# A change to a kernel

A Trainium2 kernel in raw Bass. Each change is traced through the code before it is run; then its result is given, and at the end why.

## The inputs

From the reference program:

~~~python
kernel_name = 'mk_adaln_d1_jaxref_r8_e2c904'
~~~

The reference program's inputs, by name, type and shape:

~~~text
L0_attn_x: float32 [4, 512, 256]
L0_attn_Wq: float32 [128, 256]
L0_attn_Wk: float32 [128, 256]
L0_attn_Wv: float32 [256, 256]
L0_attn_Wg: float32 [256, 256]
L0_attn_Wo: float32 [256, 256]
L0_attn_gnorm_w: float32 [64]
L0_ffn_W1: float32 [1024, 256]
L0_ffn_W2: float32 [256, 1024]
L0_ffn_W3: float32 [1024, 256]
L0_c: float32 [4, 256]
L0_wmod: float32 [256, 1536]
~~~

## The kernel

This version passes the check below. Parts that the changes do not touch are left out, as marked.

~~~python
from contextlib import ExitStack
import numpy as np
import concourse.bass as bass
from concourse import mybir
P = 128
B, N, D = 4, 512, 256
HEADS, DK, DV = 4, 32, 64
HID = 1024
TILES = N // P
KC = D // P
QK = 2 * HEADS * DK
VG = 2 * HEADS * DV
HB = HID // P
PIECES = 4
PW = HID // PIECES
EPS = 1e-5
MIN_GATE = 0.25
SA, CA, GA, SB, CB, GB = range(6)
F32 = mybir.dt.float32
F32R = mybir.dt.float32r
ALU = mybir.AluOpType
ACT = mybir.ActivationFunctionType
AX = mybir.AxisListType
C_IDENT, C_CAUSAL, C_HADAMARD, C_BLOCKS, C_END = 0, P, 2 * P, 3 * P, 3 * P + HEADS * DV
class Signal:
    def __init__(self, sem, per):
        self.sem, self.per = sem, per
    def after(self, batch, k):
        return batch * self.per + k
def steps(text):
    return [(w[0], int(w[1])) for w in text.split()]
FIRST = steps("M0 R0 T0 X0 P0 P1 G0 P2 P3 J0 Q0 X1 S0 K0 J1 X2 S1 O0 K1 J2 X3 S2 O1 K2 R1 S3 O2 X4 O3 V0 N0 R2 Y0 "
              "W0 H0 W1 R3 L0")
STEADY = steps("T0 U0 P0 U1 P1 D0 P2 U2 P3 D1 Q0 U3 S0 K0 D2 S1 O0 U4 K1 D3 S2 O1 U5 K2 S3 D4 O2 U6 O3 D5 N0 U7 "
               "Y0 D6 W0 W1 D7 L0 F0")
LAST = steps("U0 U1 D0 U2 D1 U3 D2 U4 D3 U5 D4 U6 D5 U7 D6 D7 F0")
class Signal:
    def __init__(self, sem, per):
        self.sem, self.per = sem, per
    def after(self, batch, k):
        return batch * self.per + k
def adaln_block_kernel(nc, x, c_t, w_qkvg, w_o, gnorm, w13, w2, wmod, consts, select, cos, sin, out):
    with ExitStack() as ctx:
        def sb(name, shape, dt=F32, scope=ctx):
            return scope.enter_context(nc.sbuf_tensor(name, shape, dt))
        def bank(name):
            return ctx.enter_context(nc.psum_tensor(name, [P, 512], F32))
        def sem(name, per=0):
            return Signal(ctx.enter_context(nc.semaphore(name)), per)
        xres = sb("xres", [P, B, TILES, D])
        mod_cols = sb("mod_cols", [P, B, 4, KC])
        gates = sb("gates", [P, B, 2, D])
        cst = sb("cst", [P, C_END])
        ident, causal = cst[:, C_IDENT:C_IDENT + P], cst[:, C_CAUSAL:C_CAUSAL + P]
        hadamard, blocks = cst[:, C_HADAMARD:C_HADAMARD + P], cst[:, C_BLOCKS:C_END]
        had_r = sb("had_r", [P, P], F32R)
        cos_sb, sin_sb = sb("cos_sb", [P, TILES, QK]), sb("sin_sb", [P, TILES, QK])
        gnorm_in, gnorm_sb = sb("gnorm_in", [P, DV]), sb("gnorm_sb", [P, DV])
        mhalf = sb("mhalf", [P, TILES * HEADS])
        eps_ln, eps_rms = sb("eps_ln", [P, TILES]), sb("eps_rms", [P, TILES * HEADS])
        c_sb, sc_sb = sb("c_sb", [P, KC, B]), sb("sc_sb", [P, KC, B])
        mv1 = sb("mv1", [P, B, TILES, 2])
        ve1, rs1 = sb("ve1", [P, B, TILES]), sb("rs1", [P, B, TILES])
# ... lines 64 to 68 left out
        mod_cur = sb("mod_cur", [P, 4, KC])
        mv2, ve2, rs2 = sb("mv2", [P, TILES, 2]), sb("ve2", [P, TILES]), sb("rs2", [P, TILES])
        xn = sb("xn", [P, TILES, D])
        h32 = sb("h32", [P, KC, N])
        p32 = h32[:, :, :].rearrange("p k (h i) -> p k h i", h=HEADS)
        h1_hi, h1_lo = sb("h1_hi", [P, KC, N], F32R), sb("h1_lo", [P, KC, N], F32R)
# ... lines 75 to 86 left out
        ss, vo, rso = (sb(n, [P, TILES, HEADS]) for n in ("ss", "vo", "rso"))
        tmp = sb("tmp", [P, 2, D])
# ... lines 89 to 105 left out
        h2_hi, h2_lo = sb("h2_hi", [P, KC, N], F32R), sb("h2_lo", [P, KC, N], F32R)
        silu1, hid32 = sb("silu1", [P, 2, N]), sb("hid32", [P, 2, N])
        hid_hi, hid_lo = sb("hid_hi", [P, 2, N], F32R), sb("hid_lo", [P, 2, N], F32R)
        pa, pb, pc, pstate = bank("pa"), bank("pb"), bank("pc"), bank("pstate")
        pu1, pu3, pacc0, pacc1 = bank("pu1"), bank("pu3"), bank("pacc0"), bank("pacc1")
        pvg, po, pacc, pffn = (pb, pc), (pa, pb), (pacc0, pacc1), (pu1, pu3, pacc0, pacc1)
        in_x0, in_xr, in_c, in_cst, in_mod1, in_mod2, in_wqkvg, in_wo, in_w2, in_cos, in_sin, in_gn, in_sel = (
            sem("in_" + n) for n in "x0 xr c cst mod1 mod2 wqkvg wo w2 cos sin gn sel".split())
        in_w13 = [sem(f"in_w13_{i}") for i in range(PIECES)]
        a_sc, a_gn, a_wqkvg, d_wqkvg, a_wo, d_wo_lo, a_w13, d_w13 = (
            sem(n) for n in "a_sc a_gn a_wqkvg d_wqkvg a_wo d_wo_lo a_w13 d_w13".split())
        t_cols1, t_cols2, t_rows, t_gates, d_cols1, d_cols2, d_rows, a_gates = (
            sem(n) for n in "t_cols1 t_cols2 t_rows t_gates d_cols1 d_cols2 d_rows a_gates".split())
        d_st1, d_mv1, p_ve1, p_rs1, p_mhalf, p_zero = (
            sem(n) for n in "d_st1 d_mv1 p_ve1 p_rs1 p_mhalf p_zero".split())
        p_fly, a_had, a_fly, d_fly, t_had, a_w2, d_w2 = (
            sem(n) for n in "p_fly a_had a_fly d_fly t_had a_w2 d_w2".split())
        d_cur, d_cur2, d_xn1, d_qb, a_qb, a_k, p_k, p_vo, p_rso, d_y = (
            sem(n, 1) for n in "d_cur d_cur2 d_xn1 d_qb a_qb a_k p_k p_vo p_rso d_y".split())
        t_xn1, d_h1, a_h1, p_h1, t_qkt, a_qkt, d_qkt = (
            sem(n, 2) for n in "t_xn1 d_h1 a_h1 p_h1 t_qkt a_qkt d_qkt".split())
        t_qk, t_vg, d_rope, p_rope, a_vg, d_vlo, p_gg = (
            sem(n, TILES) for n in "t_qk t_vg d_rope p_rope a_vg d_vlo p_gg".split())
        t_s, d_p, a_p, p_p, t_o, a_sq, d_y0, d_ss = (
            sem(n, TILES) for n in "t_s d_p a_p p_p t_o a_sq d_y0 d_ss".split())
        t_kv, d_s, a_s, p_s = (sem(n, TILES - 1) for n in "t_kv d_s a_s p_s".split())
        t_yt, a_yt, d_yt, t_wo, d_wo, d_x1, d_st2, d_mv2, p_ve2, p_rs2, d_xn2, t_xn2, d_h2, a_h2, p_h2 = (
            sem(n, 2) for n in
            "t_yt a_yt d_yt t_wo d_wo d_x1 d_st2 d_mv2 p_ve2 p_rs2 d_xn2 t_xn2 d_h2 a_h2 p_h2".split())
        t_u1, t_u3, a_silu, d_hid, a_hid, p_hid, t_d = (
            sem(n, HB) for n in "t_u1 t_u3 a_silu d_hid a_hid p_hid t_d".split())
        d_fin, d_out, stored = sem("d_fin", 2), sem("d_out", 2), sem("stored", 16)
        def run(engine, step):
            for kind, k in FIRST:
                step(kind, k, 0, None)
            with engine.Fori(1, B) as b:
                for kind, k in STEADY:
                    step(kind, k, b, b - 1)
            for kind, k in LAST:
                step(kind, k, None, B - 1)
# ... lines 146 to 167 left out
            def store(f):
                sp.wait_ge(d_out.sem, d_out.after(f, 2))
                sp.dma_start(out[f].rearrange("(t p) d -> p t d", p=P), xres[:, f]).then_inc(stored.sem, 16)
# ... lines 171 to 175 left out
        def _(pe):
            def three(ps, parts, start=True, stop=True):
                ops = [(a, c) for (ah, al), (ch, cl) in parts for a, c in ((ah, ch), (ah, cl), (al, ch))]
                for n, (a, c) in enumerate(ops):
                    mm = pe.matmul(ps, a, c, start=start and n == 0, stop=stop and n == len(ops) - 1,
                                   skip_group_check=True)
                return mm
            def columns(parts, at, done):
                for part in parts:
                    for h in range(KC):
                        col = part * D + h * P
                        for kc in range(KC):
                            mm = pe.matmul(pu1[:, at:at + B], wmod_sb[:, kc, col:col + P], sc_sb[:, kc, :],
                                           start=(kc == 0), stop=(kc == KC - 1))
                        at += B
                mm.then_inc(done.sem, 1)
            def step(kind, k, b, f):
                first = b == 0 if isinstance(b, int) else False
                if kind == "M":
                    pe.wait_ge(in_mod1.sem, 16)
                    pe.wait_ge(a_sc.sem, 1)
                    columns((SA, CA), 0, t_cols1)
                elif kind == "G":
                    pe.wait_ge(in_mod2.sem, 16)
                    pe.wait_ge(in_sel.sem, 16)
                    pe.wait_ge(d_cols1.sem, 1)
                    columns((SB, CB), 2 * KC * B, t_cols2)
                    for n, part in enumerate((GA, GB)):
                        for kc in range(KC):
                            mm = pe.matmul(pu3[0:B, n * D:(n + 1) * D], sc_sb[:, kc, :],
                                           wmod_sb[:, kc, part * D:(part + 1) * D],
                                           start=(kc == 0), stop=(kc == KC - 1))
                    mm.then_inc(t_rows.sem, 1)
                    pe.wait_ge(d_rows.sem, 4)
                    for n in range(B):
                        pe.matmul(pffn[n][:, :], sel_sb[:, n, :], gate_row,
                                  start=True, stop=True).then_inc(t_gates.sem, 1)
                elif kind == "T":
                    if first:
                        pe.wait_ge(in_cst.sem, 16)
                    pe.wait_ge(d_xn1.sem, d_xn1.after(b, 1))
                    for kc in range(KC):
                        for t in range(TILES):
                            mm = pe.transpose((pa, pb)[kc][:, t * P:(t + 1) * P],
                                              xn[:, t, kc * P:(kc + 1) * P], ident)
                        mm.then_inc(t_xn1.sem, 1)
                elif kind == "P":
                    if k == 0:
                        pe.wait_ge(p_h1.sem, p_h1.after(b, KC))
                        if first:
                            pe.wait_ge(d_wqkvg.sem, 1)
                    else:
# ... lines 228 to 261 left out
                elif kind == "O":
# ... lines 263 to 269 left out
                    for h in range(HEADS):
                        cols = slice(h * DV, (h + 1) * DV)
                        mm = three(po[k % 2][:, cols], [((p_hi[:, k % 2, h], p_lo[:, k % 2, h]),
                                                         (v_hi[:, k, cols], v_lo[:, k, cols]))],
                                   start=(k == 0 and h == 0), stop=(h == HEADS - 1))
                    mm.then_inc(t_o.sem, 1)
                elif kind == "Y":
                    pe.wait_ge(d_y.sem, d_y.after(b, 1))
                    for kc in range(KC):
                        for t in range(TILES):
                            mm = pe.transpose((pa, pb)[kc][:, t * P:(t + 1) * P],
                                              xn[:, t, kc * P:(kc + 1) * P], ident)
                        mm.then_inc(t_yt.sem, 1)
                elif kind == "W":
                    if k == 0:
                        pe.wait_ge(d_yt.sem, d_yt.after(b, KC))
                        if first:
                            pe.wait_ge(d_wo_lo.sem, 1)
                    for j in range(2):
                        tok = slice((2 * k + j) * P, (2 * k + j + 1) * P)
                        mm = three((pc, pa)[k][:, j * D:(j + 1) * D],
                                   [((h1_hi[:, kc, tok], h1_lo[:, kc, tok]), (wo_hi[:, kc], wo_lo[:, kc]))
                                    for kc in range(KC)])
                    mm.then_inc(t_wo.sem, 1)
                elif kind == "L":
                    pe.wait_ge(d_xn2.sem, d_xn2.after(b, 2))
                    for kc in range(KC):
                        for t in range(TILES):
                            mm = pe.transpose((pb, pc)[kc][:, t * P:(t + 1) * P],
                                              xn[:, t, kc * P:(kc + 1) * P], ident)
                        mm.then_inc(t_xn2.sem, 1)
                elif kind == "H":
                    pe.wait_ge(a_gates.sem, B)
# ... lines 303 to 306 left out
                                  ).then_inc(t_had.sem, 1)
                elif kind == "U":
                    if k == 0:
                        pe.wait_ge(p_h2.sem, p_h2.after(f, KC))
                        pe.wait_ge(d_w2.sem, len(pffn))
                        pe.wait_ge(d_w13.sem, PIECES)
                    piece, col = divmod(k * P, PW)
# ... lines 314 to 332 left out
        def _(dve):
            def step(kind, k, b, f):
                first = b == 0 if isinstance(b, int) else False
                if kind == "R":
# ... lines 337 to 339 left out
                    for t in range(TILES):
                        ins = dve.bn_stats(stats1[:, t, :], xres[:, k, t])
                    ins.then_inc(d_st1.sem, 1)
                    dve.wait_ge(d_st1.sem, k + 1)
                    for t in range(TILES):
                        ins = dve.bn_aggr(mv1[:, k, t], stats1[:, t, :])
                    ins.then_inc(d_mv1.sem, 1)
                elif kind == "M":
                    dve.wait_ge(t_cols1.sem, 1)
                    for n, add in ((0, 0.0), (1, 1.0)):
                        ins = dve.tensor_scalar(mod_cols[:, :, n, :], pu1[:, n * KC * B:(n + 1) * KC * B].rearrange(
                            "p (h b) -> p b h", b=B), add, None, ALU.add)
                    ins.then_inc(d_cols1.sem, 1)
                elif kind == "G":
                    dve.wait_ge(t_cols2.sem, 1)
                    for n, add in ((2, 0.0), (3, 1.0)):
                        ins = dve.tensor_scalar(mod_cols[:, :, n, :], pu1[:, n * KC * B:(n + 1) * KC * B].rearrange(
                            "p (h b) -> p b h", b=B), add, None, ALU.add)
                    ins.then_inc(d_cols2.sem, 1)
                    dve.wait_ge(t_rows.sem, 1)
                    dve.tensor_scalar(gate_row, pu3[0:B, :], 0.0, 2.0, ALU.is_ge, ALU.mult
                                      ).then_inc(d_rows.sem, 1)
                    dve.wait_ge(d_rows.sem, 1)
                    dve.scalar_tensor_tensor(out=gate_size, in0=gate_row, scalar=-1.0, in1=pu3[0:B, :],
                                             op0=ALU.add, op1=ALU.mult).then_inc(d_rows.sem, 1)
                    dve.wait_ge(d_rows.sem, 2)
                    dve.tensor_scalar(gate_size, gate_size, MIN_GATE, None, ALU.max).then_inc(d_rows.sem, 1)
# ... lines 367 to 392 left out
                elif kind == "T":
                    dve.wait_ge(p_rs1.sem, 1 if first else B)
                    if not first:
                        dve.wait_ge(d_mv1.sem, B)
                    dve.wait_ge(d_cols1.sem, 1)
                    dve.tensor_copy(mod_cur[:, 0:2], mod_cols[:, b, 0:2])
                    dve.tensor_copy(rs_cur[:], rs1[:, b])
                    dve.tensor_copy(mv_cur[:], mv1[:, b]).then_inc(d_cur.sem, 1)
                    dve.wait_ge(d_cur.sem, d_cur.after(b, 1))
                    for t in range(TILES):
                        ins = dve.tensor_scalar(xn[:, t], xres[:, b, t], mv_cur[:, t, 0:1], rs_cur[:, t:t + 1],
                                                ALU.subtract, ALU.mult)
                    ins.then_inc(d_xn1.sem, 1)
                    if not first:
                        dve.wait_ge(p_h2.sem, p_h2.after(b - 1, 2))
                    for kc in range(KC):
                        dve.wait_ge(t_xn1.sem, t_xn1.after(b, kc + 1))
                        dve.tensor_scalar(h32[:, kc], (pa, pb)[kc][:, :], mod_cur[:, 1, kc:kc + 1],
                                          mod_cur[:, 0, kc:kc + 1], ALU.mult, ALU.add).then_inc(d_h1.sem, 1)
                elif kind == "P":
                    if first and k == 0:
                        dve.wait_ge(in_cos.sem, 16)
                        dve.wait_ge(in_sin.sem, 16)
# ... lines 416 to 444 left out
                elif kind == "K":
                    dve.wait_ge(t_kv.sem, t_kv.after(b, k + 1))
                    if k:
                        dve.wait_ge(p_s.sem, p_s.after(b, k))
                    dve.tensor_tensor(s32[:], pstate[:, 0:HEADS * DV], blocks, ALU.mult).then_inc(d_s.sem, 1)
                elif kind == "O":
                    dve.wait_ge(a_sq.sem, a_sq.after(b, k + 1))
                    dve.wait_ge(p_gg.sem, p_gg.after(b, k + 1))
                    dve.tensor_tensor(xn[:, k], po[k % 2][:, 0:D], gg[:, k], ALU.mult).then_inc(d_y0.sem, 1)
                    dve.reduce_sum(ss[:, k], sq[:, k % 2].rearrange("p (h v) -> p h v", h=HEADS), AX.X
                                   ).then_inc(d_ss.sem, 1)
                elif kind == "N":
                    dve.wait_ge(p_rso.sem, p_rso.after(b, 1))
                    dve.wait_ge(d_y0.sem, d_y0.after(b, TILES))
                    y = xn[:].rearrange("p t (h v) -> p (t h) v", h=HEADS)
                    dve.tensor_tensor(y, y, rso[:].rearrange("p t h -> p (t h)").unsqueeze(2).to_broadcast(
                        [P, TILES * HEADS, DV]), ALU.mult).then_inc(d_y.sem, 1)
                elif kind == "Y":
                    for kc in range(KC):
                        dve.wait_ge(a_yt.sem, a_yt.after(b, kc + 1))
                        dve.tensor_tensor(h1_lo[:, kc], (pa, pb)[kc][:, :], h1_hi[:, kc].bitcast(F32),
                                          ALU.subtract).then_inc(d_yt.sem, 1)
                elif kind == "W":
                    dve.wait_ge(t_wo.sem, t_wo.after(b, k + 1))
                    if first and k == 0:
                        dve.wait_ge(a_gates.sem, B)
                    pair = slice(2 * k, 2 * k + 2)
                    dve.tensor_tensor(tmp[:], (pc, pa)[k][:, :].rearrange("p (t d) -> p t d", t=2),
                                      gates[:, b, 0].unsqueeze(1).to_broadcast([P, 2, D]), ALU.mult
                                      ).then_inc(d_wo.sem, 1)
                    dve.wait_ge(d_wo.sem, d_wo.after(b, k + 1))
                    dve.tensor_tensor(x1[:, pair], xres[:, b, pair], tmp[:], ALU.add).then_inc(d_x1.sem, 1)
                    dve.wait_ge(d_x1.sem, d_x1.after(b, k + 1))
                    for t in (2 * k, 2 * k + 1):
                        ins = dve.bn_stats(stats[:, t, :], x1[:, t])
                    ins.then_inc(d_st2.sem, 1)
                    dve.wait_ge(d_st2.sem, d_st2.after(b, k + 1))
                    dve.tensor_scalar(xres[:, b, pair], x1[:, pair], 1.0, None, ALU.mult)
                    for t in (2 * k, 2 * k + 1):
                        ins = dve.bn_aggr(mv2[:, t], stats[:, t, :])
                    ins.then_inc(d_mv2.sem, 1)
                elif kind == "L":
                    if first:
                        dve.wait_ge(d_cols2.sem, 1)
                    dve.tensor_copy(mod_cur[:, 2:4], mod_cols[:, b, 2:4]).then_inc(d_cur2.sem, 1)
                    for n in range(2):
                        dve.wait_ge(p_rs2.sem, p_rs2.after(b, n + 1))
                        for t in (2 * n, 2 * n + 1):
                            ins = dve.tensor_scalar(xn[:, t], x1[:, t], mv2[:, t, 0:1], rs2[:, t:t + 1],
                                                    ALU.subtract, ALU.mult)
                        ins.then_inc(d_xn2.sem, 1)
                    dve.wait_ge(d_cur2.sem, d_cur2.after(b, 1))
                    for kc in range(KC):
                        dve.wait_ge(t_xn2.sem, t_xn2.after(b, kc + 1))
                        dve.tensor_scalar(h32[:, kc], (pb, pc)[kc][:, :], mod_cur[:, 3, kc:kc + 1],
                                          mod_cur[:, 2, kc:kc + 1], ALU.mult, ALU.add).then_inc(d_h2.sem, 1)
                elif kind == "U":
                    dve.wait_ge(t_u3.sem, t_u3.after(f, k + 1))
                    dve.wait_ge(a_silu.sem, a_silu.after(f, k + 1))
                    if k >= 2:
# ... lines 505 to 521 left out
        def _(act):
# ... lines 523 to 526 left out
            def step(kind, k, b, f):
                first = b == 0 if isinstance(b, int) else False
                if kind == "X" and k == 0:
                    act.wait_ge(in_wqkvg.sem, 16)
                    act.activation(wqkvg_hi[:], stage_qkvg[:], ACT.Copy).then_inc(a_wqkvg.sem, 1)
                    act.wait_ge(in_cst.sem, 16)
                    act.activation(had_r[:], hadamard, ACT.Copy).then_inc(a_had.sem, 1)
                elif kind == "X":
                    if k == 1:
                        act.wait_ge(in_wo.sem, 16)
                        act.activation(wo_hi[:], stage_wo[:], ACT.Copy).then_inc(a_wo.sem, 1)
                    act.wait_ge(in_w13[k - 1].sem, 16)
                    act.activation(w13_hi[:, k - 1], stage_13[:, (k - 1) % 2], ACT.Copy).then_inc(a_w13.sem, 1)
                elif kind == "G":
                    for n in range(B):
                        act.wait_ge(t_gates.sem, n + 1)
                        act.activation(gates[:, n].rearrange("p g d -> p (g d)"), pffn[n][:, :], ACT.Copy
                                       ).then_inc(a_gates.sem, 1)
                elif kind == "V":
                    act.wait_ge(p_fly.sem, 3)
                    act.activation(w2_hi[:], fly1[:], ACT.Copy).then_inc(a_fly.sem, 1)
                elif kind == "H":
                    act.wait_ge(t_had.sem, len(pffn))
                    for n, ps in enumerate(pffn):
                        act.activation(w2_hi[:, 2 * n:2 * n + 2, :], ps[:, :].rearrange("p (n d) -> p n d", n=2),
                                       ACT.Copy, scale=HID ** -0.5).then_inc(a_w2.sem, 1)
                elif kind == "T":
                    for kc in range(KC):
# ... lines 555 to 576 left out
                elif kind == "S":
                    act.wait_ge(d_p.sem, d_p.after(b, k + 1))
                    act.activation(p_hi[:, k % 2], p32[:, k % 2], ACT.Copy).then_inc(a_p.sem, 1)
                elif kind == "K":
                    act.wait_ge(d_s.sem, d_s.after(b, k + 1))
                    act.activation(s_hi[:, k % 2], s32[:], ACT.Copy).then_inc(a_s.sem, 1)
                elif kind == "O":
                    act.wait_ge(t_o.sem, t_o.after(b, k + 1))
                    if k >= 2:
                        act.wait_ge(d_ss.sem, d_ss.after(b, k - 1))
                    act.activation(sq[:, k % 2], po[k % 2][:, 0:D], ACT.Square).then_inc(a_sq.sem, 1)
                elif kind == "Y":
                    for kc in range(KC):
                        act.wait_ge(t_yt.sem, t_yt.after(b, kc + 1))
                        act.activation(h1_hi[:, kc], (pa, pb)[kc][:, :], ACT.Copy).then_inc(a_yt.sem, 1)
                elif kind == "L":
                    for kc in range(KC):
                        act.wait_ge(d_h2.sem, d_h2.after(b, kc + 1))
                        act.activation(h2_hi[:, kc], h32[:, kc], ACT.Copy).then_inc(a_h2.sem, 1)
                elif kind == "U":
                    act.wait_ge(t_u1.sem, t_u1.after(f, k + 1))
                    if k >= 2:
                        act.wait_ge(d_hid.sem, d_hid.after(f, k - 1))
                    act.activation(silu1[:, k % 2], pu1[:, :], ACT.Silu).then_inc(a_silu.sem, 1)
                    act.wait_ge(d_hid.sem, d_hid.after(f, k + 1))
                    if k >= 2:
# ... lines 603 to 606 left out
        def _(pool):
            pool.memset(eps_ln[:], EPS).then_inc(p_mhalf.sem, 1)
            pool.memset(eps_rms[:], DV * EPS).then_inc(p_mhalf.sem, 1)
            pool.memset(mhalf[:], -0.5).then_inc(p_mhalf.sem, 1)
            def step(kind, k, b, f):
                first = b == 0 if isinstance(b, int) else False
                if kind == "R":
                    pool.wait_ge(p_mhalf.sem, 3)
                    pool.wait_ge(d_mv1.sem, k + 1)
                    pool.tensor_tensor(ve1[:, k], mv1[:, k, :, 1], eps_ln[:], ALU.add).then_inc(p_ve1.sem, 1)
                    pool.wait_ge(p_ve1.sem, k + 1)
                    pool.tensor_tensor(rs1[:, k], ve1[:, k], mhalf[:, 0:TILES], ALU.pow).then_inc(p_rs1.sem, 1)
                elif kind == "G":
                    pool.wait_ge(t_rows.sem, 1)
                    pool.wait_ge(d_wqkvg.sem, 1)
                    pool.memset(qb_hi[:].bitcast(F32), 0.0).then_inc(p_zero.sem, 1)
# ... lines 623 to 630 left out
                    pool.tensor_tensor(dst[:, :, 0], src[:, :, 0], src[:, :, 1], ALU.add)
                    pool.tensor_tensor(dst[:, :, 1], src[:, :, 0], src[:, :, 1], ALU.subtract
                                       ).then_inc(p_fly.sem, 1)
                elif kind == "T":
                    for kc in range(KC):
                        pool.wait_ge(a_h1.sem, a_h1.after(b, kc + 1))
                        pool.tensor_tensor(h1_lo[:, kc], h32[:, kc], h1_hi[:, kc].bitcast(F32), ALU.subtract
                                           ).then_inc(p_h1.sem, 1)
                elif kind == "P":
                    pool.wait_ge(d_rope.sem, d_rope.after(b, k + 1))
                    pool.tensor_tensor(qk[:, k], rope_a[:, k % 2], rope_b[:, k % 2], ALU.add
# ... lines 642 to 649 left out
                elif kind == "Q":
                    pool.wait_ge(a_k.sem, a_k.after(b, 1))
                    pool.tensor_tensor(k_lo[:], qk[:, :, P:2 * P], k_hi[:].bitcast(F32), ALU.subtract
                                       ).then_inc(p_k.sem, 1)
                elif kind == "S":
                    pool.wait_ge(a_p.sem, a_p.after(b, k + 1))
# ... lines 656 to 659 left out
                    pool.tensor_tensor(s_lo[:, k % 2], s32[:], s_hi[:, k % 2].bitcast(F32), ALU.subtract
                                       ).then_inc(p_s.sem, 1)
                elif kind == "N":
                    pool.wait_ge(d_ss.sem, d_ss.after(b, TILES))
                    pool.tensor_tensor(vo[:].rearrange("p t h -> p (t h)"), ss[:].rearrange("p t h -> p (t h)"),
                                       eps_rms[:], ALU.add).then_inc(p_vo.sem, 1)
                    pool.wait_ge(p_vo.sem, p_vo.after(b, 1))
                    pool.tensor_tensor(rso[:].rearrange("p t h -> p (t h)"), vo[:].rearrange("p t h -> p (t h)"),
                                       mhalf[:], ALU.pow).then_inc(p_rso.sem, 1)
                elif kind == "W":
                    pair = slice(2 * k, 2 * k + 2)
                    pool.wait_ge(d_mv2.sem, d_mv2.after(b, k + 1))
                    pool.tensor_tensor(ve2[:, pair], mv2[:, pair, 1], eps_ln[:, 0:2], ALU.add).then_inc(p_ve2.sem, 1)
                    pool.wait_ge(p_ve2.sem, p_ve2.after(b, k + 1))
                    pool.tensor_tensor(rs2[:, pair], ve2[:, pair], mhalf[:, 0:2], ALU.pow).then_inc(p_rs2.sem, 1)
                elif kind == "L":
                    for kc in range(KC):
                        pool.wait_ge(a_h2.sem, a_h2.after(b, kc + 1))
                        pool.tensor_tensor(h2_lo[:, kc], h32[:, kc], h2_hi[:, kc].bitcast(F32), ALU.subtract
                                           ).then_inc(p_h2.sem, 1)
                elif kind == "U":
                    pool.wait_ge(a_hid.sem, a_hid.after(f, k + 1))
                    pool.tensor_tensor(hid_lo[:, k % 2], hid32[:, k % 2], hid_hi[:, k % 2].bitcast(F32),
                                       ALU.subtract).then_inc(p_hid.sem, 1)
            run(pool, step)
def constants():
    i = np.arange(P)
    head = np.arange(QK) % P // DK
# ... lines 688 to 706 left out
def rows_to_partitions(w):
    return np.ascontiguousarray(w.reshape(-1, P, w.shape[1]).transpose(1, 0, 2))
def kernel(L0_attn_x, L0_attn_Wq, L0_attn_Wk, L0_attn_Wv, L0_attn_Wg, L0_attn_Wo, L0_attn_gnorm_w,
# ... lines 710 to 729 left out
    args = [nc.dram_tensor(name, a.shape, mybir.dt.from_np(a.dtype), kind="ExternalInput").ap()
            for name, a in arrays.items()]
    args.append(nc.dram_tensor("out", (B, N, D), F32, kind="ExternalOutput").ap())
# ... lines 733 to 735 left out
~~~

## The check

Each version is built for the chip and then run in the instruction-level simulator with its race detector on. The run must end, and the outputs must be finite and agree with the reference within bounds. A version can fail by a data race, a semaphore race, a deadlock, NaN or inf, wrong values, a read of memory that it has not written, or a refusal by the build. The simulator fills memory that was never written with NaN and refuses most reads of bytes that still belong to an earlier tile.

## Change 1, to the kernel above

~~~diff
--- before.py
+++ after.py
@@ -22,17 +22,12 @@
 ACT = mybir.ActivationFunctionType
 AX = mybir.AxisListType
 C_IDENT, C_CAUSAL, C_HADAMARD, C_BLOCKS, C_END = 0, P, 2 * P, 3 * P, 3 * P + HEADS * DV
-class Signal:
-    def __init__(self, sem, per):
-        self.sem, self.per = sem, per
-    def after(self, batch, k):
-        return batch * self.per + k
 def steps(text):
     return [(w[0], int(w[1])) for w in text.split()]
-FIRST = steps("M0 R0 T0 X0 P0 P1 G0 P2 P3 J0 Q0 X1 S0 K0 J1 X2 S1 O0 K1 J2 X3 S2 O1 K2 R1 S3 O2 X4 O3 V0 N0 R2 Y0 "
-              "W0 H0 W1 R3 L0")
-STEADY = steps("T0 U0 P0 U1 P1 D0 P2 U2 P3 D1 Q0 U3 S0 K0 D2 S1 O0 U4 K1 D3 S2 O1 U5 K2 S3 D4 O2 U6 O3 D5 N0 U7 "
-               "Y0 D6 W0 W1 D7 L0 F0")
+FIRST = steps("R0 T0 M0 X0 P0 P1 P2 P3 G0 J0 Q0 G1 X1 S0 K0 J1 S1 X2 O0 K1 J2 S2 O1 X3 K2 S3 O2 R1 X4 N0 O3 V0 N1 "
+              "Y0 R2 W0 Y1 H0 W1 R3 L0")
+STEADY = steps("T0 U0 P0 P1 P2 P3 D0 Q0 U1 D1 S0 K0 S1 U2 O0 K1 S2 D2 O1 K2 S3 U3 O2 D3 N0 O3 U4 Y0 D4 W0 N1 Y1 U5 "
+               "W1 D5 U6 U7 D6 L0 D7 F0")
 LAST = steps("U0 U1 D0 U2 D1 U3 D2 U4 D3 U5 D4 U6 D5 U7 D6 D7 F0")
 class Signal:
     def __init__(self, sem, per):
@@ -56,8 +51,8 @@
         had_r = sb("had_r", [P, P], F32R)
         cos_sb, sin_sb = sb("cos_sb", [P, TILES, QK]), sb("sin_sb", [P, TILES, QK])
         gnorm_in, gnorm_sb = sb("gnorm_in", [P, DV]), sb("gnorm_sb", [P, DV])
-        mhalf = sb("mhalf", [P, TILES * HEADS])
-        eps_ln, eps_rms = sb("eps_ln", [P, TILES]), sb("eps_rms", [P, TILES * HEADS])
+        mhalf = sb("mhalf", [P, 2 * HEADS])
+        eps_ln, eps_rms = sb("eps_ln", [P, TILES]), sb("eps_rms", [P, 2 * HEADS])
         c_sb, sc_sb = sb("c_sb", [P, KC, B]), sb("sc_sb", [P, KC, B])
         mv1 = sb("mv1", [P, B, TILES, 2])
         ve1, rs1 = sb("ve1", [P, B, TILES]), sb("rs1", [P, B, TILES])
@@ -108,7 +103,8 @@
         hid_hi, hid_lo = sb("hid_hi", [P, 2, N], F32R), sb("hid_lo", [P, 2, N], F32R)
         pa, pb, pc, pstate = bank("pa"), bank("pb"), bank("pc"), bank("pstate")
         pu1, pu3, pacc0, pacc1 = bank("pu1"), bank("pu3"), bank("pacc0"), bank("pacc1")
-        pvg, po, pacc, pffn = (pb, pc), (pa, pb), (pacc0, pacc1), (pu1, pu3, pacc0, pacc1)
+        pvg, po, py, pw = (pb, pc), (pa, pb), (pc, pb), (pa, pc)
+        pacc, pffn = (pacc0, pacc1), (pu1, pu3, pacc0, pacc1)
         in_x0, in_xr, in_c, in_cst, in_mod1, in_mod2, in_wqkvg, in_wo, in_w2, in_cos, in_sin, in_gn, in_sel = (
             sem("in_" + n) for n in "x0 xr c cst mod1 mod2 wqkvg wo w2 cos sin gn sel".split())
         in_w13 = [sem(f"in_w13_{i}") for i in range(PIECES)]
@@ -120,18 +116,18 @@
             sem(n) for n in "d_st1 d_mv1 p_ve1 p_rs1 p_mhalf p_zero".split())
         p_fly, a_had, a_fly, d_fly, t_had, a_w2, d_w2 = (
             sem(n) for n in "p_fly a_had a_fly d_fly t_had a_w2 d_w2".split())
-        d_cur, d_cur2, d_xn1, d_qb, a_qb, a_k, p_k, p_vo, p_rso, d_y = (
-            sem(n, 1) for n in "d_cur d_cur2 d_xn1 d_qb a_qb a_k p_k p_vo p_rso d_y".split())
-        t_xn1, d_h1, a_h1, p_h1, t_qkt, a_qkt, d_qkt = (
-            sem(n, 2) for n in "t_xn1 d_h1 a_h1 p_h1 t_qkt a_qkt d_qkt".split())
+        d_cur, d_cur1, d_cur2, d_xn1, d_qb, a_qb, a_k, p_k = (
+            sem(n, 1) for n in "d_cur d_cur1 d_cur2 d_xn1 d_qb a_qb a_k p_k".split())
+        t_xn1, d_h1, a_h1, d_h1lo, t_qkt, a_qkt, d_qkt = (
+            sem(n, 2) for n in "t_xn1 d_h1 a_h1 d_h1lo t_qkt a_qkt d_qkt".split())
         t_qk, t_vg, d_rope, p_rope, a_vg, d_vlo, p_gg = (
             sem(n, TILES) for n in "t_qk t_vg d_rope p_rope a_vg d_vlo p_gg".split())
         t_s, d_p, a_p, p_p, t_o, a_sq, d_y0, d_ss = (
             sem(n, TILES) for n in "t_s d_p a_p p_p t_o a_sq d_y0 d_ss".split())
         t_kv, d_s, a_s, p_s = (sem(n, TILES - 1) for n in "t_kv d_s a_s p_s".split())
-        t_yt, a_yt, d_yt, t_wo, d_wo, d_x1, d_st2, d_mv2, p_ve2, p_rs2, d_xn2, t_xn2, d_h2, a_h2, p_h2 = (
+        t_yt, a_yt, d_yt, t_wo, d_wo, d_x1, d_st2, d_mv2, p_ve2, p_rs2, d_xn2, t_xn2, d_h2, a_h2, d_h2lo, p_vo, p_rso, d_y = (
             sem(n, 2) for n in
-            "t_yt a_yt d_yt t_wo d_wo d_x1 d_st2 d_mv2 p_ve2 p_rs2 d_xn2 t_xn2 d_h2 a_h2 p_h2".split())
+            "t_yt a_yt d_yt t_wo d_wo d_x1 d_st2 d_mv2 p_ve2 p_rs2 d_xn2 t_xn2 d_h2 a_h2 d_h2lo p_vo p_rso d_y".split())
         t_u1, t_u3, a_silu, d_hid, a_hid, p_hid, t_d = (
             sem(n, HB) for n in "t_u1 t_u3 a_silu d_hid a_hid p_hid t_d".split())
         d_fin, d_out, stored = sem("d_fin", 2), sem("d_out", 2), sem("stored", 16)
@@ -195,7 +191,7 @@
                     pe.wait_ge(in_mod1.sem, 16)
                     pe.wait_ge(a_sc.sem, 1)
                     columns((SA, CA), 0, t_cols1)
-                elif kind == "G":
+                elif kind == "G" and k == 0:
                     pe.wait_ge(in_mod2.sem, 16)
                     pe.wait_ge(in_sel.sem, 16)
                     pe.wait_ge(d_cols1.sem, 1)
@@ -206,6 +202,7 @@
                                            wmod_sb[:, kc, part * D:(part + 1) * D],
                                            start=(kc == 0), stop=(kc == KC - 1))
                     mm.then_inc(t_rows.sem, 1)
+                elif kind == "G":
                     pe.wait_ge(d_rows.sem, 4)
                     for n in range(B):
                         pe.matmul(pffn[n][:, :], sel_sb[:, n, :], gate_row,
@@ -221,7 +218,7 @@
                         mm.then_inc(t_xn1.sem, 1)
                 elif kind == "P":
                     if k == 0:
-                        pe.wait_ge(p_h1.sem, p_h1.after(b, KC))
+                        pe.wait_ge(d_h1lo.sem, d_h1lo.after(b, KC))
                         if first:
                             pe.wait_ge(d_wqkvg.sem, 1)
                     else:
@@ -274,20 +271,21 @@
                                    start=(k == 0 and h == 0), stop=(h == HEADS - 1))
                     mm.then_inc(t_o.sem, 1)
                 elif kind == "Y":
-                    pe.wait_ge(d_y.sem, d_y.after(b, 1))
-                    for kc in range(KC):
-                        for t in range(TILES):
-                            mm = pe.transpose((pa, pb)[kc][:, t * P:(t + 1) * P],
-                                              xn[:, t, kc * P:(kc + 1) * P], ident)
-                        mm.then_inc(t_yt.sem, 1)
+                    pe.wait_ge(d_y.sem, d_y.after(b, k + 1))
+                    for kc in range(KC):
+                        for j in range(2):
+                            mm = pe.transpose(py[k][:, (2 * kc + j) * P:(2 * kc + j + 1) * P],
+                                              xn[:, 2 * k + j, kc * P:(kc + 1) * P], ident)
+                    mm.then_inc(t_yt.sem, 1)
                 elif kind == "W":
+                    pe.wait_ge(d_yt.sem, d_yt.after(b, k + 1))
                     if k == 0:
-                        pe.wait_ge(d_yt.sem, d_yt.after(b, KC))
+                        pe.wait_ge(d_y0.sem, d_y0.after(b, 3))
                         if first:
                             pe.wait_ge(d_wo_lo.sem, 1)
                     for j in range(2):
                         tok = slice((2 * k + j) * P, (2 * k + j + 1) * P)
-                        mm = three((pc, pa)[k][:, j * D:(j + 1) * D],
+                        mm = three(pw[k][:, j * D:(j + 1) * D],
                                    [((h1_hi[:, kc, tok], h1_lo[:, kc, tok]), (wo_hi[:, kc], wo_lo[:, kc]))
                                     for kc in range(KC)])
                     mm.then_inc(t_wo.sem, 1)
@@ -295,7 +293,7 @@
                     pe.wait_ge(d_xn2.sem, d_xn2.after(b, 2))
                     for kc in range(KC):
                         for t in range(TILES):
-                            mm = pe.transpose((pb, pc)[kc][:, t * P:(t + 1) * P],
+                            mm = pe.transpose((pb, pa)[kc][:, t * P:(t + 1) * P],
                                               xn[:, t, kc * P:(kc + 1) * P], ident)
                         mm.then_inc(t_xn2.sem, 1)
                 elif kind == "H":
@@ -307,7 +305,7 @@
                                   ).then_inc(t_had.sem, 1)
                 elif kind == "U":
                     if k == 0:
-                        pe.wait_ge(p_h2.sem, p_h2.after(f, KC))
+                        pe.wait_ge(d_h2lo.sem, d_h2lo.after(f, KC))
                         pe.wait_ge(d_w2.sem, len(pffn))
                         pe.wait_ge(d_w13.sem, PIECES)
                     piece, col = divmod(k * P, PW)
@@ -344,13 +342,7 @@
                     for t in range(TILES):
                         ins = dve.bn_aggr(mv1[:, k, t], stats1[:, t, :])
                     ins.then_inc(d_mv1.sem, 1)
-                elif kind == "M":
-                    dve.wait_ge(t_cols1.sem, 1)
-                    for n, add in ((0, 0.0), (1, 1.0)):
-                        ins = dve.tensor_scalar(mod_cols[:, :, n, :], pu1[:, n * KC * B:(n + 1) * KC * B].rearrange(
-                            "p (h b) -> p b h", b=B), add, None, ALU.add)
-                    ins.then_inc(d_cols1.sem, 1)
-                elif kind == "G":
+                elif kind == "G" and k == 0:
                     dve.wait_ge(t_cols2.sem, 1)
                     for n, add in ((2, 0.0), (3, 1.0)):
                         ins = dve.tensor_scalar(mod_cols[:, :, n, :], pu1[:, n * KC * B:(n + 1) * KC * B].rearrange(
@@ -394,8 +386,6 @@
                     dve.wait_ge(p_rs1.sem, 1 if first else B)
                     if not first:
                         dve.wait_ge(d_mv1.sem, B)
-                    dve.wait_ge(d_cols1.sem, 1)
-                    dve.tensor_copy(mod_cur[:, 0:2], mod_cols[:, b, 0:2])
                     dve.tensor_copy(rs_cur[:], rs1[:, b])
                     dve.tensor_copy(mv_cur[:], mv1[:, b]).then_inc(d_cur.sem, 1)
                     dve.wait_ge(d_cur.sem, d_cur.after(b, 1))
@@ -403,12 +393,24 @@
                         ins = dve.tensor_scalar(xn[:, t], xres[:, b, t], mv_cur[:, t, 0:1], rs_cur[:, t:t + 1],
                                                 ALU.subtract, ALU.mult)
                     ins.then_inc(d_xn1.sem, 1)
-                    if not first:
-                        dve.wait_ge(p_h2.sem, p_h2.after(b - 1, 2))
+                    if first:
+                        dve.wait_ge(t_cols1.sem, 1)
+                        for n, add in ((0, 0.0), (1, 1.0)):
+                            ins = dve.tensor_scalar(mod_cols[:, :, n, :], pu1[:, n * KC * B:(n + 1) * KC * B
+                                                                              ].rearrange("p (h b) -> p b h", b=B),
+                                                    add, None, ALU.add)
+                        ins.then_inc(d_cols1.sem, 1)
+                        dve.wait_ge(d_cols1.sem, 1)
+                    dve.tensor_copy(mod_cur[:, 0:2], mod_cols[:, b, 0:2]).then_inc(d_cur1.sem, 1)
+                    dve.wait_ge(d_cur1.sem, d_cur1.after(b, 1))
                     for kc in range(KC):
                         dve.wait_ge(t_xn1.sem, t_xn1.after(b, kc + 1))
                         dve.tensor_scalar(h32[:, kc], (pa, pb)[kc][:, :], mod_cur[:, 1, kc:kc + 1],
                                           mod_cur[:, 0, kc:kc + 1], ALU.mult, ALU.add).then_inc(d_h1.sem, 1)
+                    for kc in range(KC):
+                        dve.wait_ge(a_h1.sem, a_h1.after(b, kc + 1))
+                        dve.tensor_tensor(h1_lo[:, kc], h32[:, kc], h1_hi[:, kc].bitcast(F32), ALU.subtract
+                                          ).then_inc(d_h1lo.sem, 1)
                 elif kind == "P":
                     if first and k == 0:
                         dve.wait_ge(in_cos.sem, 16)
@@ -454,22 +456,23 @@
                     dve.reduce_sum(ss[:, k], sq[:, k % 2].rearrange("p (h v) -> p h v", h=HEADS), AX.X
                                    ).then_inc(d_ss.sem, 1)
                 elif kind == "N":
-                    dve.wait_ge(p_rso.sem, p_rso.after(b, 1))
-                    dve.wait_ge(d_y0.sem, d_y0.after(b, TILES))
-                    y = xn[:].rearrange("p t (h v) -> p (t h) v", h=HEADS)
-                    dve.tensor_tensor(y, y, rso[:].rearrange("p t h -> p (t h)").unsqueeze(2).to_broadcast(
-                        [P, TILES * HEADS, DV]), ALU.mult).then_inc(d_y.sem, 1)
+                    dve.wait_ge(p_rso.sem, p_rso.after(b, k + 1))
+                    pair = slice(2 * k, 2 * k + 2)
+                    y = xn[:, pair].rearrange("p t (h v) -> p (t h) v", h=HEADS)
+                    dve.wait_ge(d_y0.sem, d_y0.after(b, 2 * k + 2))
+                    dve.tensor_tensor(y, y, rso[:, pair].rearrange("p t h -> p (t h)").unsqueeze(2).to_broadcast(
+                        [P, 2 * HEADS, DV]), ALU.mult).then_inc(d_y.sem, 1)
                 elif kind == "Y":
-                    for kc in range(KC):
-                        dve.wait_ge(a_yt.sem, a_yt.after(b, kc + 1))
-                        dve.tensor_tensor(h1_lo[:, kc], (pa, pb)[kc][:, :], h1_hi[:, kc].bitcast(F32),
-                                          ALU.subtract).then_inc(d_yt.sem, 1)
+                    dve.wait_ge(a_yt.sem, a_yt.after(b, k + 1))
+                    tok = slice(2 * k * P, (2 * k + 2) * P)
+                    dve.tensor_tensor(h1_lo[:, :, tok], py[k][:, :].rearrange("p (k n) -> p k n", k=KC),
+                                      h1_hi[:, :, tok].bitcast(F32), ALU.subtract).then_inc(d_yt.sem, 1)
                 elif kind == "W":
                     dve.wait_ge(t_wo.sem, t_wo.after(b, k + 1))
                     if first and k == 0:
                         dve.wait_ge(a_gates.sem, B)
                     pair = slice(2 * k, 2 * k + 2)
-                    dve.tensor_tensor(tmp[:], (pc, pa)[k][:, :].rearrange("p (t d) -> p t d", t=2),
+                    dve.tensor_tensor(tmp[:], pw[k][:, :].rearrange("p (t d) -> p t d", t=2),
                                       gates[:, b, 0].unsqueeze(1).to_broadcast([P, 2, D]), ALU.mult
                                       ).then_inc(d_wo.sem, 1)
                     dve.wait_ge(d_wo.sem, d_wo.after(b, k + 1))
@@ -496,8 +499,12 @@
                     dve.wait_ge(d_cur2.sem, d_cur2.after(b, 1))
                     for kc in range(KC):
                         dve.wait_ge(t_xn2.sem, t_xn2.after(b, kc + 1))
-                        dve.tensor_scalar(h32[:, kc], (pb, pc)[kc][:, :], mod_cur[:, 3, kc:kc + 1],
+                        dve.tensor_scalar(h32[:, kc], (pb, pa)[kc][:, :], mod_cur[:, 3, kc:kc + 1],
                                           mod_cur[:, 2, kc:kc + 1], ALU.mult, ALU.add).then_inc(d_h2.sem, 1)
+                    for kc in range(KC):
+                        dve.wait_ge(a_h2.sem, a_h2.after(b, kc + 1))
+                        dve.tensor_tensor(h2_lo[:, kc], h32[:, kc], h2_hi[:, kc].bitcast(F32), ALU.subtract
+                                          ).then_inc(d_h2lo.sem, 1)
                 elif kind == "U":
                     dve.wait_ge(t_u3.sem, t_u3.after(f, k + 1))
                     dve.wait_ge(a_silu.sem, a_silu.after(f, k + 1))
@@ -537,7 +544,7 @@
                         act.activation(wo_hi[:], stage_wo[:], ACT.Copy).then_inc(a_wo.sem, 1)
                     act.wait_ge(in_w13[k - 1].sem, 16)
                     act.activation(w13_hi[:, k - 1], stage_13[:, (k - 1) % 2], ACT.Copy).then_inc(a_w13.sem, 1)
-                elif kind == "G":
+                elif kind == "G" and k == 1:
                     for n in range(B):
                         act.wait_ge(t_gates.sem, n + 1)
                         act.activation(gates[:, n].rearrange("p g d -> p (g d)"), pffn[n][:, :], ACT.Copy
@@ -586,9 +593,9 @@
                         act.wait_ge(d_ss.sem, d_ss.after(b, k - 1))
                     act.activation(sq[:, k % 2], po[k % 2][:, 0:D], ACT.Square).then_inc(a_sq.sem, 1)
                 elif kind == "Y":
-                    for kc in range(KC):
-                        act.wait_ge(t_yt.sem, t_yt.after(b, kc + 1))
-                        act.activation(h1_hi[:, kc], (pa, pb)[kc][:, :], ACT.Copy).then_inc(a_yt.sem, 1)
+                    act.wait_ge(t_yt.sem, t_yt.after(b, k + 1))
+                    act.activation(h1_hi[:, :, 2 * k * P:(2 * k + 2) * P],
+                                   py[k][:, :].rearrange("p (k n) -> p k n", k=KC), ACT.Copy).then_inc(a_yt.sem, 1)
                 elif kind == "L":
                     for kc in range(KC):
                         act.wait_ge(d_h2.sem, d_h2.after(b, kc + 1))
@@ -616,7 +623,7 @@
                     pool.tensor_tensor(ve1[:, k], mv1[:, k, :, 1], eps_ln[:], ALU.add).then_inc(p_ve1.sem, 1)
                     pool.wait_ge(p_ve1.sem, k + 1)
                     pool.tensor_tensor(rs1[:, k], ve1[:, k], mhalf[:, 0:TILES], ALU.pow).then_inc(p_rs1.sem, 1)
-                elif kind == "G":
+                elif kind == "G" and k == 0:
                     pool.wait_ge(t_rows.sem, 1)
                     pool.wait_ge(d_wqkvg.sem, 1)
                     pool.memset(qb_hi[:].bitcast(F32), 0.0).then_inc(p_zero.sem, 1)
@@ -631,11 +638,6 @@
                     pool.tensor_tensor(dst[:, :, 0], src[:, :, 0], src[:, :, 1], ALU.add)
                     pool.tensor_tensor(dst[:, :, 1], src[:, :, 0], src[:, :, 1], ALU.subtract
                                        ).then_inc(p_fly.sem, 1)
-                elif kind == "T":
-                    for kc in range(KC):
-                        pool.wait_ge(a_h1.sem, a_h1.after(b, kc + 1))
-                        pool.tensor_tensor(h1_lo[:, kc], h32[:, kc], h1_hi[:, kc].bitcast(F32), ALU.subtract
-                                           ).then_inc(p_h1.sem, 1)
                 elif kind == "P":
                     pool.wait_ge(d_rope.sem, d_rope.after(b, k + 1))
                     pool.tensor_tensor(qk[:, k], rope_a[:, k % 2], rope_b[:, k % 2], ALU.add
@@ -660,23 +662,17 @@
                     pool.tensor_tensor(s_lo[:, k % 2], s32[:], s_hi[:, k % 2].bitcast(F32), ALU.subtract
                                        ).then_inc(p_s.sem, 1)
                 elif kind == "N":
-                    pool.wait_ge(d_ss.sem, d_ss.after(b, TILES))
-                    pool.tensor_tensor(vo[:].rearrange("p t h -> p (t h)"), ss[:].rearrange("p t h -> p (t h)"),
-                                       eps_rms[:], ALU.add).then_inc(p_vo.sem, 1)
-                    pool.wait_ge(p_vo.sem, p_vo.after(b, 1))
-                    pool.tensor_tensor(rso[:].rearrange("p t h -> p (t h)"), vo[:].rearrange("p t h -> p (t h)"),
-                                       mhalf[:], ALU.pow).then_inc(p_rso.sem, 1)
+                    s2, v2, r2 = (t[:, 2 * k:2 * k + 2].rearrange("p t h -> p (t h)") for t in (ss, vo, rso))
+                    pool.wait_ge(d_ss.sem, d_ss.after(b, 2 * k + 2))
+                    pool.tensor_tensor(v2, s2, eps_rms[:], ALU.add).then_inc(p_vo.sem, 1)
+                    pool.wait_ge(p_vo.sem, p_vo.after(b, k + 1))
+                    pool.tensor_tensor(r2, v2, mhalf[:], ALU.pow).then_inc(p_rso.sem, 1)
                 elif kind == "W":
                     pair = slice(2 * k, 2 * k + 2)
                     pool.wait_ge(d_mv2.sem, d_mv2.after(b, k + 1))
                     pool.tensor_tensor(ve2[:, pair], mv2[:, pair, 1], eps_ln[:, 0:2], ALU.add).then_inc(p_ve2.sem, 1)
                     pool.wait_ge(p_ve2.sem, p_ve2.after(b, k + 1))
                     pool.tensor_tensor(rs2[:, pair], ve2[:, pair], mhalf[:, 0:2], ALU.pow).then_inc(p_rs2.sem, 1)
-                elif kind == "L":
-                    for kc in range(KC):
-                        pool.wait_ge(a_h2.sem, a_h2.after(b, kc + 1))
-                        pool.tensor_tensor(h2_lo[:, kc], h32[:, kc], h2_hi[:, kc].bitcast(F32), ALU.subtract
-                                           ).then_inc(p_h2.sem, 1)
                 elif kind == "U":
                     pool.wait_ge(a_hid.sem, a_hid.after(f, k + 1))
                     pool.tensor_tensor(hid_lo[:, k % 2], hid32[:, k % 2], hid_hi[:, k % 2].bitcast(F32),
~~~

### Trace

1. The hunks in order.
   - The duplicate `Signal` is dropped. FIRST and STEADY are reordered, with G, N and Y split into two steps each.
   - `mhalf` and `eps_rms` shrink from 16 to 8 columns.
   - `py = (pc, pb)` and `pw = (pa, pc)` are added.
   - `d_cur1`, `d_h1lo` and `d_h2lo` appear, and `p_h1` and `p_h2` go. `p_vo`, `p_rso` and `d_y` move to 2 per batch.
   - PE: G splits; P0 and U0 wait on the new names; Y is per token pair; W0 gains a `d_y0` wait; L uses pb and pa.
   - DVE: M folds into T; h1_lo and h2_lo move here from Pool; N and Y are by pair; W reads `pw`.
   - ACT: the gate copy moves to G1; Y is by pair.
   - Pool: G work stays at k == 0; the T and L bodies go; N is by pair.

2. Does the new head of FIRST ("R0 T0 M0") block? DVE T0 waits `p_rs1` 1 from Pool R0, then increments `d_xn1` to 1 before it waits `t_cols1`. PE T0 waits `d_xn1` 1, transposes into pa and pb, then runs M0 and increments `t_cols1`. DVE then writes `mod_cols`, waits `d_cols1` 1, copies to `mod_cur`, and waits `d_cur1.after(0,1)` = 1. M0 also needs `a_sc`. Its producer is left out, but the printed ACT chain opens at X, so no printed step of ACT is put ahead of it. No cycle appears.

3. `mod_cur[:, 0:2]` is a pointer scalar, and the Trainium skill's VectorE page says that a same-engine read after write needs a semaphore. The copy increments `d_cur1` and `dve.wait_ge(d_cur1.sem, d_cur1.after(b, 1))` precedes the reads. For b = 3 the value is 4, with one increment per batch.

4. G split. PE G0 waits `d_cols1` 1, writes pu1 columns 16 to 31 and pu3, and increments `t_cols2` and `t_rows`. DVE G0 makes `d_rows` 4 (its last increment is left out). PE then goes J0, Q0, G1. DVE needs nothing from G1 in G0, so `d_rows` 4 arrives. G1 overwrites pu1 and pu3; DVE's reads of both precede the later `d_rows` counts. ACT's copies now sit at G1 and wait `t_gates` n+1. DVE W0 waits `a_gates` 4, after G1 on ACT.
   Question: does anything in J0 or Q0 overwrite `sel_sb` or `gate_row` before G1 reads them? The allocations are in the left-out lines, so this stays open and is not counted as a fault.

5. h1_lo on DVE. h32[:, kc] is written, `d_h1` is incremented, ACT writes h1_hi, and DVE waits `a_h1` 1 then 2 before the subtract. `a_h1` depends on `d_h1`, so h32 is complete too. PE P0 waits `d_h1lo` 2, and 2b+2 later. Old readers of h1_lo are W's matmuls of b-1; `t_xn1` comes after them on PE, and DVE has waited it. Both inputs are SBUF on all partitions. In STEADY ACT does T0 before U0 and PE's T0 needs only `d_xn1`, so the wait cannot hang there.

6. The removed DVE wait `p_h2.after(b - 1, 2)` protected h32 from Pool's read in L. Pool no longer reads h32 there. DVE reads it itself, and the wait on `d_cur` in its next T0 covers those reads; ACT's read is closed by `a_h2`, waited in L. p32 aliases h32: Pool reads it in S, and L's write must follow Pool's S3. PE O3 consumes p_lo; its wait is in left-out lines, but it must come before the matmul that reads `p_lo`, and `t_xn2` follows O3 on PE. S0's write over h32 follows DVE's own reads and `a_h1`.

7. h2_lo. ACT L0 overwrites h2_hi while batch f still may use it in U. STEADY has U7 before L0 on PE, and ACT waits `d_h2`, which waits `t_xn2`, issued after U7. TensorE matmuls complete in order. U0 waits `d_h2lo.after(f, 2)` = 2 for f = 0 and 8 for f = 3. D7 after L0 uses the hid buffers, not h2.

8. Pool N by pair. k = 0: `d_ss` 2, then `p_vo` 1, `p_rso` 1; k = 1: `d_ss` 4, `p_vo` 2, `p_rso` 2. For b = 3 they are 14, 7, 7 and 16, 8, 8, matching per = 2. `s2`, `v2`, `r2` are [P, 8], equal to `eps_rms` and `mhalf`. The other printed uses, `mhalf[:, 0:TILES]` and `0:2`, fit in 8.

9. DVE N0 now precedes O3. It waits `p_rso` 1 (needing only O0 and O1) and `d_y0` 2, then scales xn[:, 0:2] and makes `d_y` 1. O3 then writes xn[:, 3], disjoint. N1 waits `d_y0` 4. In STEADY both Pool and DVE have W0 before N1: Pool W0 waits `d_mv2` 1 from DVE W0, which waits `t_wo` 1, which PE W0 gives after `d_yt` 1 and `d_y0` 3. None depends on N1. FIRST places N1 ahead of Y0 and needs only `d_ss` 4.

10. Bank pc: Y0 writes it after PE O3. Its earlier users include pvg tiles 1 and 3, and S may use it (left out). O3 needs v_lo, p_lo and S3's result, so those readers are finished through O3's operands. ACT and DVE read py[0] in turn; DVE waits `a_yt` 1, so the two do not collide. W1 writes pc after `d_yt` 2, past both reads of Y0.

11. Bank pa: last used by O2. ACT squares it, DVE waits `a_sq` 3, reads it, and makes `d_y0` 3. PE W0's `pe.wait_ge(d_y0.sem, d_y0.after(b, 3))` closes it. Even without that line `d_y` 1 would cover O2, which DVE does before N0. L's kc = 1 writes pa: `d_xn2` 2 follows DVE's read for W0.

12. Bank pb: last used by O3. PE Y1 waits `d_y` 2, and N1 waits `d_y0` 4, after ACT's `a_sq` 4. L's kc = 0 writes pb after PE W1 waited `d_yt` 2, which follows both reads of Y1. Next T0 writes pa and pb after `d_xn1`, later on DVE than L's reads, whose `d_h2` was confirmed through `a_h2`.

13. Y's layout: transpose (kc, j) goes to columns (2kc+j)·128. The view "p (k n) -> p k n" gives k = kc and n = 256 tokens. For k = 1 the target tokens are 256 to 511. W1 reads tokens (2+j)·128, the same ones. Y1's h1 writes and W0's reads at 0 to 255 are disjoint. `t_yt`, `a_yt` and `d_yt` still rise by 2 per batch. DVE takes one PSUM input and one SBUF input, which is legal.

14. FFN order: U0 D0 U1 D1 … U5 D5 U6 U7 D6 L0 D7. At U7 slot 1 is free after D5, which precedes it. D6 needs `p_hid` 7 and D7 `p_hid` 8, produced with no dependence on D6. The slot waits are partly left out, but the LAST order, which has U(k+1) before D(k), asks as much of them.

15. P0 to P3 now come before G0. Pool's `memset(qb_hi)` waits `t_rows` and still precedes Q0. That wait suggests storage shared with setup data, so P2 and P3 writes ahead of G0's reads of `wmod_sb` raise the same question as step 4; P0 and P1 already preceded G0. Left-out lines decide it.

16. No printed line after the change uses `p_h1`, `p_h2` or the M branch of DVE. The riskiest new access is W0's write of pa, ordered by the `d_y0` wait of 3. Nothing printed fails; what remains is shared storage around the moved G steps. The forecast is a pass.

Verdict before the run: it passes the check (chance of passing: 80 in 100).

### Result

The version passed the check.

## Why change 1 passed

A near version deadlocked:

~~~text
DeadlockException: Deadlock detected!
simulate(): machine quiescent with 27 timeline(s) still parked — deadlock:
  core 0 I-1206: parked on SemWait { wait: SyncWait { sync_type: semaphore, id: 132, ant_name: Some("a_gates"), wait_mode: sem_ge_imm, wait_value: Some(4), wait_reg: None }, receive_overhead_ns: 7 }
  core 0 I-1677: parked on SemWait { wait: SyncWait { sync_type: semaphore, id: 143, ant_name: Some("t_had"), wait_mode: sem_ge_imm, wait_value: Some(4), wait_reg: None }, receive_overhead_ns: 8 }
[cut]
~~~

From that version to this one:

~~~diff
--- before.py
+++ after.py
@@ -23,9 +23,4 @@
 AX = mybir.AxisListType
 C_IDENT, C_CAUSAL, C_HADAMARD, C_BLOCKS, C_END = 0, P, 2 * P, 3 * P, 3 * P + HEADS * DV
-class Signal:
-    def __init__(self, sem, per):
-        self.sem, self.per = sem, per
-    def after(self, batch, k):
-        return batch * self.per + k
 def steps(text):
     return [(w[0], int(w[1])) for w in text.split()]
@@ -34,16 +29,4 @@
 STEADY = steps("T0 U0 P0 P1 P2 P3 D0 Q0 U1 D1 S0 K0 S1 U2 O0 K1 S2 D2 O1 K2 S3 U3 O2 D3 N0 O3 U4 Y0 D4 W0 N1 Y1 U5 "
                "W1 D5 U6 U7 D6 L0 D7 F0")
-LAST = steps("U0 U1 D0 U2 D1 U3 D2 U4 D3 U5 D4 U6 D5 U7 D6 D7 F0")
-class Signal:
-    def __init__(self, sem, per):
-        self.sem, self.per = sem, per
-    def after(self, batch, k):
-        return batch * self.per + k
-def steps(text):
-    return [(w[0], int(w[1])) for w in text.split()]
-FIRST = steps("M0 R0 T0 X0 P0 P1 G0 P2 P3 J0 Q0 X1 S0 K0 J1 X2 S1 O0 K1 J2 X3 S2 O1 K2 R1 S3 O2 X4 O3 V0 N0 R2 Y0 "
-              "W0 H0 W1 R3 L0")
-STEADY = steps("T0 U0 P0 U1 P1 D0 P2 U2 P3 D1 Q0 U3 S0 K0 D2 S1 O0 U4 K1 D3 S2 O1 U5 K2 S3 D4 O2 U6 O3 D5 N0 U7 "
-               "Y0 D6 W0 W1 D7 L0 F0")
 LAST = steps("U0 U1 D0 U2 D1 U3 D2 U4 D3 U5 D4 U6 D5 U7 D6 D7 F0")
 class Signal:
~~~

The easiest place to break is the pairing of split steps with schedule entries. The branches `kind == "G"`, `"N"` and `"Y"` now expect k = 1 as well, and `run` only calls what the tables list.

PE's gate matmuls, which raise `t_gates`, and ACT's copies, which raise `a_gates`, stand only in G1. The passing FIRST holds "G0 J0 Q0 G1", before "W0 Y1 H0". So `a_gates` reaches 4 before DVE's W0 and PE's H0 wait for it.

The near version has the old tables defined again after the new ones, and in Python the later binding is used. That FIRST has only G0, N0 and Y0. G1 never runs, and `a_gates` stays at 0. DVE W0 and PE H0 both wait for 4; the message prints one `a_gates` wait, I-1206, and its engine is not named. ACT's H branch waits `t_had` 4, which PE's H0 would raise; that is likely I-1677. The missing Y1 would also leave `d_yt` at 1 where W1 needs 2 (not run that far).

The rule comes from the code and the message: a wait needs its increments on some executed step. Removing the second tables makes the new ones effective.

On a chip. No chip run of this version is shown, and a pass in the simulator leaves that open.

The trace in hindsight. The forecast was right. Step 4 decided it: it follows G1 on PE and ACT and sees `a_gates` 4 ahead of DVE's W0. Steps 8 and 9 do the same for the second N, and steps 12 and 13 for the second Y. The trace never names the rebinding risk, but it traces the tables that are in force.

Step 9 is false in "needs only `d_ss` 4": that is Pool's N1 first wait; DVE's N1 waits `p_rso` 2 and `d_y0` 4. Both are met in FIRST, so nothing changes.

Steps 2, 4, 6, 10, 14 and 15 rested partly on left-out lines. The pass settles for the simulator the open doubts of steps 4 and 15 about storage shared with the G steps.

To carry over. When a change splits a step of a table-driven schedule in two, check that the tables last bound before use list every new step index, and that no cycle of waits holds its increments back.
